# A change to a kernel

A Trainium2 kernel in raw Bass. Each change is traced through the code before it is run; then its result is given, and at the end why.

## The inputs

From the reference program:

~~~python
kernel_name = 'mk_adaln_d1_jaxref_r8_4765b1'
~~~

The reference program's inputs, by name, type and shape:

~~~text
L0_attn_hidden_states: float32 [8, 256, 256]
L0_attn_Wq: float32 [256, 32, 64]
L0_attn_bq: float32 [32, 64]
L0_attn_Wk: float32 [256, 8, 64]
L0_attn_bk: float32 [8, 64]
L0_attn_Wv: float32 [256, 8, 64]
L0_attn_bv: float32 [8, 64]
L0_attn_Wo: float32 [32, 64, 256]
L0_attn_bo: float32 [256]
L0_attn_sinks: float32 [32]
L0_ffn_gate_w: float32 [256, 64]
L0_ffn_bias: float32 [64]
L0_ffn_w_gate: float32 [64, 256, 96]
L0_ffn_w_up: float32 [64, 256, 96]
L0_ffn_w_down: float32 [64, 96, 256]
L0_ffn_ws_gate: float32 [256, 96]
L0_ffn_ws_up: float32 [256, 96]
L0_ffn_ws_down: float32 [96, 256]
L0_c: float32 [8, 256]
L0_wmod: float32 [256, 1536]
~~~

## The kernel

This version passes the check below. Parts that the changes do not touch are left out, as marked.

~~~python
from contextlib import ExitStack
import numpy as np
import concourse.bass as bass
from concourse import mybir
F32, F32R, BF16, U32, I32 = (mybir.dt.float32, mybir.dt.float32r, mybir.dt.bfloat16,
                             mybir.dt.uint32, mybir.dt.int32)
ALU = mybir.AluOpType
ACT = mybir.ActivationFunctionType
AX = mybir.AxisListType
P = 128
B, S, M = 8, 256, 256
H, HKV, D = 32, 8, 64
R = H // HKV
NT = S // P
# ... lines 15 to 21 left out
E, K, F = 64, 6, 96
G, KG = 8, 4
CAP = 2 * (2 * 128 * K // E)
# ... lines 25 to 90 left out
def build(nc, t):
# ... lines 92 to 94 left out
    with ExitStack() as ctx:
# ... lines 96 to 100 left out
        slot_weight = sb("slot_weight", [P, B * NT, K])
# ... lines 102 to 105 left out
        with ExitStack() as c:
            def sa(name, shape, dt=F32):
                return sb(name, shape, dt, c)
            k = dict(
                x=x, ident=ident, slot_index=slot_index, slot_weight=slot_weight,
# ... lines 111 to 128 left out
        experts(nc, t, w, x, ident, slot_index, slot_weight, xbuf, ybuf, mod_dram)
# ... lines 130 to 136 left out
def setup(nc, t, k, late, zero, xbuf, mod_dram):
    with ExitStack() as c:
        def sb(name, shape, dt=F32):
            return c.enter_context(nc.sbuf_tensor(name, shape, dt))
        def sem(name):
            return c.enter_context(nc.semaphore(name))
# ... lines 143 to 160 left out
        small_in, x_in, mod_in = (sem(n) for n in ("small_in", "x_in", "mod_in"))
        w_in = [sem(f"w_in{g}") for g in range(HKV)]
        const_in, zeroed = sem("const_in"), sem("zeroed")
        cond_exp, cond_step, cond_turned, cond_copied = (sem(n) for n in ("cond_exp", "cond_step", "cond_turned", "cond_copied"))
        mod_done, mod_step, mod_out, hi_done, lo_done = (sem(n) for n in ("mod_done", "mod_step", "mod_out", "hi_done", "lo_done"))
        stat_step, std_done, eps_set, neg_done, idr_done = (sem(n) for n in ("stat_step", "std_done", "eps_set", "neg_done", "idr_done"))
# ... lines 167 to 218 left out
        def _(dve):
            link_count = [0]
            def link(ins):
                link_count[0] += 1
                ins.then_inc(cond_step, 1)
# ... lines 224 to 228 left out
            link(nc.vector.tensor_tensor(cond_s[:], cond_e[:], cond[:], ALU.mult))
# ... lines 230 to 244 left out
            nc.vector.tensor_scalar(sign[:], gates, 0.0, 2.0, ALU.is_ge, ALU.mult).then_inc(mod_step, 1)
            nc.vector.scalar_tensor_tensor(size[:], gates, -1.0, gates, ALU.mult, ALU.max).then_inc(mod_step, 1)
# ... lines 247 to 250 left out
            nc.vector.tensor_tensor(gates, size[:], sign[:], ALU.mult).then_inc(mod_step, 2)
# ... lines 252 to 255 left out
            link(nc.vector.tensor_tensor(nwt[:], rstd[:], rstd[:], ALU.mult))
            link(nc.vector.tensor_scalar_add(std[:], mv[:, :, 1], EPS))
            link(nc.vector.tensor_tensor(nwt[:], nwt[:], std[:], ALU.mult))
            link(nc.vector.tensor_scalar(nwt[:], nwt[:], -0.5, 1.5, ALU.mult, ALU.add))
            link(nc.vector.tensor_tensor(rstd[:], rstd[:], nwt[:], ALU.mult))
            link(nc.vector.scalar_tensor_tensor(nmr[:], mv[:, :, 0], -1.0, rstd[:], ALU.mult, ALU.mult))
# ... lines 262 to 285 left out
def attention(nc, t, k, w, late, xbuf, mod_dram):
    x, ident = k["x"], k["ident"]
    tickets = Tickets()
    with ExitStack() as c:
# ... lines 290 to 293 left out
        def sem(name):
            return c.enter_context(nc.semaphore(name))
# ... lines 296 to 349 left out
        match = sb("match", [P, K, E])
        kmiss = sb("kmiss", [P, NT, 8])
        scatter_index = sb("scatter_index", [P, NT, 8], U32)
        has_slot = sb("has_slot", [P, NT, K], BF16)
        any_slot = sb("any_slot", [1, NT, K])
# ... lines 355 to 361 left out
        mod_a_in, mod_b_in, gate_a_in = sem("mod_a_in"), sem("mod_b_in"), sem("gate_a_in")
        preset, h_scaled, h_mult, h_ready, ht_hi_done, ht_ready = (
            sem(n) for n in ("preset", "h_scaled", "h_mult", "h_ready", "ht_hi_done", "ht_ready"))
        proj_done, proj_read, v_read, sin_done, cos_done, roped, qk_hi_done, qk_lo_done, key_again_done = (
            sem(n) for n in ("proj_done", "proj_read", "v_read", "sin_done", "cos_done", "roped", "qk_hi_done", "qk_lo_done", "key_again_done"))
        filled = [sem(f"filled{i}") for i in range(2)]
        drained = [sem(f"drained{i}") for i in range(2)]
        scores_done, row_max_done, neg_max_done, sink_arg_done, probs_done, sink_exp_done = (
            sem(n) for n in ("scores_done", "row_max_done", "neg_max_done", "sink_arg_done", "probs_done", "sink_exp_done"))
        pv_done, denom_done, heads_done, op_done = (sem(n) for n in ("pv_done", "denom_done", "heads_done", "op_done"))
        attn_read, attn_gated, x1_done, norm_step, seed_done, h2_scaled, h2_mult, h2_done = (
            sem(n) for n in ("attn_read", "attn_gated", "x1_done", "norm_step", "seed_done", "h2_scaled", "h2_mult", "h2_done"))
        sg_exp, rs_copied, sg_step, hs_step, shared_gated, x_done = (
            sem(n) for n in ("sg_exp", "rs_copied", "sg_step", "hs_step", "shared_gated", "x_done"))
        route_step, sel_done, pos_copied, scattered, index_done = (
            sem(n) for n in ("route_step", "sel_done", "pos_copied", "scattered", "index_done"))
        slots_flagged, scatters_counted = sem("slots_flagged"), sem("scatters_counted")
# ... lines 379 to 407 left out
        def norm2_modulate(eng, b):
            eng.wait_ge(h2_scaled, 2 * b + 2)
            eng.wait_ge(mod_b_in, 16 * (b + 1))
            eng.tensor_tensor(h2[:], h2[:], mod_b[:, 1:2].to_broadcast((P, NT, M)), ALU.mult).then_inc(h2_mult, 1)
            eng.wait_ge(h2_mult, b + 1)
            eng.tensor_tensor(h2[:], h2[:], mod_b[:, 0:1].to_broadcast((P, NT, M)), ALU.add).then_inc(h2_done, 1)
        @block.sync
        def _(sp):
            def load_a(b):
                sp.dma_start(mod_a[:], mod_dram[bass.ds(b, 1), 0:2].to_broadcast((P, 2, M))).then_inc(mod_a_in, 16)
            def load_gate(b):
                sp.dma_start(gate_a[:], mod_dram[bass.ds(b, 1), 2:3].to_broadcast((P, 1, M))).then_inc(gate_a_in, 16)
            def load_b(b):
                sp.dma_start(mod_b[:], mod_dram[bass.ds(b, 1), 3:6].to_broadcast((P, 3, M))).then_inc(mod_b_in, 16)
# ... lines 422 to 442 left out
        def _(pool):
            def norm_modulate(b):
# ... lines 445 to 449 left out
                nc.gpsimd.tensor_tensor(h_norm[:], h_norm[:], mod_a[:, 1:2].to_broadcast((P, NT, M)), ALU.mult)\
                    .then_inc(h_mult, 1)
                pool.wait_ge(h_mult, b + 1)
                nc.gpsimd.tensor_tensor(h_norm[:], h_norm[:], mod_a[:, 0:1].to_broadcast((P, NT, M)), ALU.add)\
                    .then_inc(h_ready, 2)
            def rope_cos(n, i):
# ... lines 456 to 458 left out
                nc.gpsimd.tensor_tensor(rope_a[:, i].rearrange("p (h d) -> p h d", d=D),
                                        qk_raw[:, i].rearrange("p (h d) -> p h d", d=D),
                                        k["cos"][:, i:i + 1].to_broadcast((P, R + 1, D)), ALU.mult).then_inc(cos_done, 1)
            def rope_add(n, i):
                pool.wait_ge(cos_done, 2 * n + i + 1)
                pool.wait_ge(sin_done, 2 * n + i + 1)
                nc.gpsimd.tensor_tensor(rope_a[:, i], rope_a[:, i], rope_b[:, i], ALU.add).then_inc(roped, 1)
# ... lines 466 to 470 left out
            def residual(b):
                pool.wait_ge(attn_read, b + 1)
                pool.wait_ge(gate_a_in, 16 * (b + 1))
                nc.gpsimd.tensor_tensor(attn[:], attn[:], gate_a[:].to_broadcast((P, NT, M)), ALU.mult)\
                    .then_inc(attn_gated, 1)
                wait_apart(pool, attn_gated, b + 1)
                xb = x[:, bass.ds(b * NT, NT)]
                nc.gpsimd.tensor_tensor(xb, xb, attn[:], ALU.add).then_inc(x1_done, 1)
            def shared_act(b):
                pool.wait_ge(sg_step, 3 * b + 3)
                pool.wait_ge(rs_copied, b + 1)
                nc.gpsimd.tensor_tensor(hs[:], sg[:, :, E:], rs[:, :, E:E + F], ALU.mult).then_inc(hs_step, 1)
                pool.wait_ge(hs_step, 2 * b + 1)
                nc.gpsimd.tensor_tensor(hs[:], hs[:], rs[:, :, E + F:], ALU.mult).then_inc(hs_step, 1)
            def add_shared(b):
                wait_apart(pool, shared_gated, b + 1)
                xb = x[:, bass.ds(b * NT, NT)]
                nc.gpsimd.tensor_tensor(xb, xb, shared[:], ALU.add).then_inc(x_done, 1)
            def scatter_rows(i, j):
                nc.gpsimd.indirect_dma_start(
                    xbuf, bass.IndirectOffsetOnAxis(ap=scatter_index[:, i, j:j + 1], axis=0),
# ... lines 492 to 498 left out
            pairs = [(i, j) for i in range(NT) for j in range(K)]
# ... lines 500 to 533 left out
            def end():
                shared_act(B - 1)
                pool.wait_ge(scatters_counted, 3)
                counts = [pool.value_load(n_scatters[0:1, i:i + 1], min_val=0, max_val=K) for i in range(NT)]
                for i, j in pairs:
                    with pool.If(counts[i] > j):
                        scatter_rows(i, j)
                add_shared(B - 1)
                pool.wait_ge(scattered, 16 * (NT * K * (B - 1) + counts[0] + counts[1]))
            rounds(pool, step, start, end)
        @block.scalar
        def _(act):
# ... lines 546 to 548 left out
            def norm_scale(b):
                if not isinstance(b, int) or b > 0:
                    act.wait_ge(ht_ready, b)
                for i in range(NT):
                    nc.scalar.activation(h_norm[:, i], x[:, bass.ds(b * NT + i, 1)], ACT.Identity,
                                         bias=k["nmr"][:, bass.ds(b * NT + i, 1)],
                                         scale=k["rstd"][:, bass.ds(b * NT + i, 1)]).then_inc(h_scaled, 1)
# ... lines 556 to 569 left out
            def positions_out(section, b, fb):
# ... lines 571 to 576 left out
                act.sem_inc(drained[bank], 1)
# ... lines 578 to 585 left out
            def norm2_scale(b):
                act.wait_ge(norm_step, NORM_STEPS * (b + 1))
                if not isinstance(b, int) or b > 0:
                    act.wait_ge(scattered, 16 * NT * K * b)
                for i in range(NT):
                    nc.scalar.activation(h2[:, i], x[:, bass.ds(b * NT + i, 1)], ACT.Identity,
# ... lines 592 to 656 left out
        def _(dve):
# ... lines 658 to 660 left out
            def ht_low(section, name, b, nb):
# ... lines 662 to 666 left out
                dve.sem_inc(drained[bank], 1)
            def add_bias(n, g, quad, i):
# ... lines 669 to 671 left out
                nc.vector.tensor_tensor(qk_raw[:, i], pj[:, 0:RW], k["bias"][:, g, 0:RW], ALU.add)\
                    .then_inc(proj_read, 1)
                nc.vector.tensor_tensor(v[:, quad, i, 0:D], pj[:, RW:GW], k["bias"][:, g, RW:GW], ALU.add)\
                    .then_inc(v_read, 1)
            def rope_sin(n, i):
# ... lines 677 to 682 left out
                nc.vector.tensor_tensor(b2, q2, sn, ALU.mult).then_inc(sin_done, 1)
# ... lines 684 to 687 left out
            def negate_maxima(n, g, par, i):
                dve.wait_ge(row_max_done, 2 * (2 * n + i) + 2)
                nc.vector.scalar_tensor_tensor(neg_max[:, par, i], row_max[:, par, i], -1.0,
                                               k["neg_sink"][:, g], ALU.mult, ALU.min).then_inc(neg_max_done, 1)
            def sink_exponents(n, g, par):
                dve.wait_ge(neg_max_done, 2 * n + 2)
                nc.vector.tensor_tensor(sink_arg[:, par], neg_max[:, par],
                                        k["sink"][:, g:g + 1].to_broadcast((P, NT, R)), ALU.add)\
                    .then_inc(sink_arg_done, 1)
            def normalise(n, par, i):
# ... lines 698 to 701 left out
                nc.vector.tensor_tensor(d, full[:, :, D:D + 1], sink_exp[:, par, i].unsqueeze(2), ALU.add)\
# ... lines 703 to 706 left out
                nc.vector.tensor_tensor(heads[:, par, i].rearrange("p (h d) -> p h d", d=D), full[:, :, 0:D],
                                        d.to_broadcast((P, R, D)), ALU.mult).then_inc(heads_done, 1)
            def attention_out(b):
# ... lines 710 to 714 left out
                nc.vector.tensor_tensor(attn[:], op[:], k["bo"][:].unsqueeze(1).to_broadcast((P, NT, M)), ALU.add)\
                    .then_inc(attn_read, 1)
            class Chain:
                def __init__(self, semaphore, total):
                    self.semaphore, self.total, self.done = semaphore, total, 0
                def __call__(self, fb, *instructions):
                    for ins in instructions:
                        ins.then_inc(self.semaphore, 1)
# ... lines 723 to 728 left out
            def norm2_stats(b):
# ... lines 730 to 732 left out
                norm(b, *[nc.vector.bn_stats(st2[:, i], x[:, bass.ds(b * NT + i, 1)]) for i in two])
                norm(b, *[nc.vector.bn_aggr(mv2[:, i], st2[:, i]) for i in two])
            def norm2_guess(b):
# ... lines 736 to 738 left out
                norm(b, nc.vector.tensor_scalar(y2[:].bitcast(I32), z2[:].bitcast(I32), -1.0, float(SEED),
                                                ALU.mult, ALU.add))
            def norm2_newton(b):
                norm(b, nc.vector.tensor_tensor(z2[:], y2[:], y2[:], ALU.mult))
                norm(b, nc.vector.scalar_tensor_tensor(z2[:], z2[:], -0.5, var2[:], ALU.mult, ALU.mult))
                norm(b, nc.vector.scalar_tensor_tensor(y2[:], z2[:], 1.5, y2[:], ALU.add, ALU.mult))
            def norm2_shift(b):
                norm(b, nc.vector.scalar_tensor_tensor(nmr2[:], mv2[:, :, 0], -1.0, y2[:], ALU.mult, ALU.mult))
# ... lines 747 to 754 left out
            def release_rs(section, b, fb):
                bank, _, _ = tickets.use(section, "RS", b)
                dve.wait_ge(rs_copied, fb + 1)
                dve.sem_inc(drained[bank], 1)
# ... lines 759 to 761 left out
            def route_bests(fb):
                pick(fb, nc.vector.tensor_tensor(sbias[:], sg[:, :, 0:E], k["r_bias"][:].unsqueeze(1).to_broadcast((P, NT, E)), ALU.add))
                pick(fb, *[nc.vector.max(top2[:, i, g], sbias[:, i, g * 8:g * 8 + 8]) for i in two for g in range(G)])
            def route_groups(fb):
                pick(fb, nc.vector.tensor_tensor(gscore[:, :, 0:G], top2[:, :, :, 0], top2[:, :, :, 1], ALU.add))
# ... lines 767 to 769 left out
            def route_candidates(fb):
                pick(fb, nc.vector.tensor_tensor(gmask[:], grep[:, :, 0:G], gscore[:, :, 0:G], ALU.not_equal))
                pick(fb, nc.vector.tensor_scalar(gneg[:], gmask[:], -1.0, BIG, ALU.add, ALU.mult),
                     nc.vector.tensor_tensor(each(cand), each(sbias), gmask[:].unsqueeze(3).to_broadcast(full), ALU.mult))
                pick(fb, nc.vector.tensor_tensor(each(cand), each(cand), gneg[:].unsqueeze(3).to_broadcast(full), ALU.add))
            def route_experts(fb):
                pick(fb, *[nc.vector.max(etop[:, i], cand[:, i]) for i in two])
                pick(fb, nc.vector.memset(etop[:, :, K:], -BIG))
                pick(fb, *[nc.vector.match_replace(erep[:, i], etop[:, i], cand[:, i], -2.0 * BIG) for i in two])
                pick(fb, nc.vector.tensor_tensor(erep[:], erep[:], cand[:], ALU.not_equal))
                pick(fb, nc.vector.tensor_tensor(each(sel), each(erep), gmask[:].unsqueeze(3).to_broadcast(full), ALU.mult))
                dve.sem_inc(sel_done, 1)
            def route_weights(fb):
                pick(fb, nc.vector.tensor_tensor(weight[:], sg[:, :, 0:E], sel[:], ALU.mult))
                pick(fb, nc.vector.tensor_reduce(wsum[:], weight[:], AX.X, ALU.add))
                pick(fb, nc.vector.reciprocal(wsum[:], wsum[:]))
                pick(fb, nc.vector.scalar_tensor_tensor(weight[:], weight[:], ROUTE_SCALE,
                                                        wsum[:].unsqueeze(2).to_broadcast((P, NT, E)), ALU.mult, ALU.mult))
            def route_slots(fb):
                dve.wait_ge(pos_copied, fb + 1)
                pick(fb, nc.vector.scalar_tensor_tensor(valid[:], pos[:], float(CAP), sel[:], ALU.is_lt, ALU.mult),
                     nc.vector.tensor_tensor(key[:], pos[:], k["slot_base"][:].unsqueeze(1).to_broadcast((P, NT, E)), ALU.add),
                     nc.vector.tensor_tensor(taken[:], taken[:], sel[:, 0], ALU.add))
                pick(fb, nc.vector.tensor_tensor(key[:], key[:], valid[:], ALU.mult),
                     nc.vector.tensor_tensor(weight[:], weight[:], valid[:], ALU.mult),
                     nc.vector.tensor_tensor(taken[:], taken[:], sel[:, 1], ALU.add))
                pick(fb, *[nc.vector.max(ktop[:, i], key[:, i]) for i in two])
            def route_index(fb):
                if not isinstance(fb, int) or fb > 0:
                    dve.wait_ge(scattered, 16 * NT * K * fb)
                pick(fb, nc.vector.tensor_scalar(kmiss[:], ktop[:], 0.0, 1.0e6, ALU.is_equal, ALU.mult))
                pick(fb, nc.vector.scalar_tensor_tensor(kmiss[:], ktop[:], -1.0, kmiss[:], ALU.add, ALU.add))
                pick(fb, nc.vector.tensor_copy(scatter_index[:], kmiss[:]),
                     nc.vector.tensor_copy(k["slot_index"][:, bass.ds(fb * NT, NT)], kmiss[:]))
                dve.sem_inc(index_done, 1)
            def count_scatters():
                nc.vector.tensor_scalar(has_slot[:], kmiss[:, :, 0:K], float(SLOTS), None, ALU.is_lt).then_inc(slots_flagged, 1)
                bank = await_full(dve, "end", "COUNT", 0)
                nc.vector.tensor_scalar(any_slot[:], tb[bank][0:1, 0:NT * K].rearrange("o (i k) -> o i k", i=NT), 0.0, None,
                                        ALU.is_gt).then_inc(scatters_counted, 1)
                dve.wait_ge(scatters_counted, 1)
                dve.sem_inc(drained[bank], 1)
                nc.vector.tensor_reduce(counts_f[:], any_slot[:], AX.X, ALU.add).then_inc(scatters_counted, 1)
                dve.wait_ge(scatters_counted, 2)
                nc.vector.tensor_copy(n_scatters[:], counts_f[:]).then_inc(scatters_counted, 1)
            def route_match(fb, i):
                wide = (P, K, E)
                pick(fb, nc.vector.tensor_tensor(match[:], key[:, i:i + 1].to_broadcast(wide),
                                                 ktop[:, i, 0:K].unsqueeze(2).to_broadcast(wide), ALU.is_equal))
                pick(fb, nc.vector.tensor_tensor(match[:], match[:], weight[:, i:i + 1].to_broadcast(wide), ALU.mult))
                pick(fb, nc.vector.tensor_reduce(k["slot_weight"][:, bass.ds(fb * NT + i, 1)], match[:].unsqueeze(1),
                                                 AX.X, ALU.add))
            def shared_out(section, b, fb):
# ... lines 823 to 825 left out
                nc.vector.tensor_tensor(shared[:], tb[bank][:, :].rearrange("p (i m) -> p i m", i=NT),
                                        mod_b[:, 2:3].to_broadcast((P, NT, M)), ALU.mult).then_inc(shared_gated, 1)
                dve.wait_ge(shared_gated, fb + 1)
                dve.sem_inc(drained[bank], 1)
# ... lines 830 to 931 left out
        def _(pe):
# ... lines 933 to 1126 left out
                pe.wait_ge(preset, 1)
                turn_norm("start", "H", 0, 0)
                for n in range(2):
                    for i in range(NT):
                        project(0, n, n, i)
                for i in range(NT):
                    turn_q("start", f"Q{i}", 0, 0, 0, i)
                turn_k("start", "KT", 0, 0, 0)
                for name in ("Q1", "KT"):
                    await_drained(pe, "start", name, 0)
            def end():
                turn_norm2("end", 0, B - 1)
                router("end", 0)
                turn_shared("end", 0, B - 1)
                shared_down("end", 0)
                positions("end", 0, B - 1)
                pe.wait_ge(slots_flagged, 1)
                bank = claim("end", "COUNT", 0)
                nc.tensor.matmul(tb[bank][0:1, 0:NT * K], k["ones_b"][:, 0:1], has_slot[:].rearrange("p i k -> p (i k)"),
                                 start=True, stop=True).then_inc(filled[bank], 1)
            rounds(pe, step, start, end)
NORM_STEPS = 2 * NT + 3 + 3 * 3 + 1
ROUTE_STEPS = (1 + NT * G) + (1 + NT + 1 + NT) + (1 + 2 + 1) + (NT + 1 + NT + 1 + 1) + 4 \
    + (3 + 3 + NT) + (1 + 1 + 2) + 3 * NT
CHUNK = 4
CS = CHUNK * CAP
RING = 4
NCHUNK = E // CHUNK
HALF = CS // 2
PAIR_ROWS = P // 2
def expert_weights(nc, ctx, base, end):
    w = dict(gate_up=[], down=[],
             gate_up_in=[ctx.enter_context(nc.semaphore(f"gate_up_in{i}")) for i in range(RING)],
             down_in=[ctx.enter_context(nc.semaphore(f"down_in{i}")) for i in range(RING)])
    at = base
    for r in range(RING):
        w["gate_up"].append(nc.alloc_sbuf_tensor_at(f"w_gate_up{r}", [P, 2, CHUNK, KM * F], F32, offset=at))
        at += 2 * CHUNK * KM * F * 4
        w["down"].append(nc.alloc_sbuf_tensor_at(f"w_down{r}", [F, CHUNK, M], F32, offset=at))
        at += CHUNK * M * 4
    assert at <= end
    return w
def load_gate_up(sp, t, w, a, r):
    e = bass.ds(a * CHUNK, CHUNK)
    for u, name in enumerate(("w_gate", "w_up")):
        sp.dma_start(w["gate_up"][r][:, u], t[name].rearrange("e (p k) f -> p e (k f)", k=KM)[:, e])\
            .then_inc(w["gate_up_in"][r], 16)
def load_down(sp, t, w, a, r):
    sp.dma_start(w["down"][r][:], t["w_down"].rearrange("e f m -> f e m")[:, bass.ds(a * CHUNK, CHUNK)])\
        .then_inc(w["down_in"][r], 16)
def experts(nc, t, w, x, ident, slot_index, slot_weight, xbuf, ybuf, mod_dram):
    with ExitStack() as c:
        def sb(name, shape, dt=F32):
            return c.enter_context(nc.sbuf_tensor(name, shape, dt))
        def sem(name):
            return c.enter_context(nc.semaphore(name))
        rows = sb("rows", [HALF, RING, 2, M])
        rows_t = sb("rows_t", [P, 2, KM, CS + PAIR_ROWS - CAP])
        ex = sb("ex", [P, 2, CHUNK // 2, F])
        hid = sb("hid", [P, 2, CHUNK // 2, F])
        hid_t = sb("hid_t", [F, 2, CHUNK // 2, P])
        out_rows = sb("out_rows", [P, 2, CHUNK // 2, M])
        has_slot = sb("all_has_slot", [P, B * NT, K], BF16)
        ones = sb("ones", [P, 1], BF16)
        any_slot = sb("all_any_slot", [1, B * NT, K])
        n_gathers = sb("n_gathers", [1, B * NT])
        n_gathers_i = sb("n_gathers_i", [1, B * NT], I32)
        arrived = sb("arrived", [1, B // 2, 2])
        n_arrivals = sb("n_arrivals", [1, B // 2, 2], I32)
        gathered = sb("gathered", [P, 2, NT, K, M])
        index = sb("index", [P, 2, NT, 8], U32)
        wts = sb("wts", [P, 2, NT, K])
        total = sb("total", [P, 2, NT, M])
        gate = sb("gate", [P, B, M])
        result = sb("result", [P, 2, NT, M])
        pt, pg, ph, pd = ([c.enter_context(nc.psum_tensor(f"{n}{i}", [P, 512], F32)) for i in range(2)]
                          for n in ("pt", "pg", "ph", "pd"))
        rows_in = [sem(f"rows_in{i}") for i in range(RING)]
        turned, turned_out, hidden_done, exp_done, act_step, hid_done, hid_turned, hid_t_done, down_done = (
            sem(n) for n in ("turned", "turned_out", "hidden_done", "exp_done", "act_step", "hid_done", "hid_turned",
                             "hid_t_done", "down_done"))
        out_done, padded, stored = sem("out_done"), sem("padded"), [sem(f"stored{i}") for i in range(2)]
        flagged, counted, count_step = sem("flagged"), sem("counted"), sem("count_step")
        gate_in, cleared, picked, sum_step, result_done = (
            sem(n) for n in ("gate_in", "cleared", "picked", "sum_step", "result_done"))
        gathered_in, written, summed = ([sem(f"{n}{i}") for i in range(2)] for n in ("gathered_in", "written", "summed"))
        block = c.enter_context(nc.Block())
        y_rows = ybuf.rearrange("(e two s) m -> two s e m", two=2, s=CAP)
        x_rows = xbuf.rearrange("(a h s) m -> s a h m", h=2, s=HALF)
        def chunks(eng, step):
            for r in range(RING):
                step(r, r)
            with eng.Fori(1, NCHUNK // RING - 1) as i:
                for r in range(RING):
                    step(i * RING + r, r)
            for r in range(RING):
                step(NCHUNK - RING + r, r)
        def exists(a):
            return not isinstance(a, int) or a < NCHUNK
        def is_first(a, n):
            return isinstance(a, int) and a < n
        @block.sync
        def _(sp):
            def load_rows(a, r):
                sp.dma_start(rows[:, r], x_rows[:, bass.ds(a, 1)]).then_inc(rows_in[r], 16)
            def refill(a, r):
                if exists(a + RING):
                    sp.wait_ge(turned, a + 1)
                    load_rows(a + RING, r)
                    sp.wait_ge(hidden_done, a + 1)
                    load_gate_up(sp, t, w, a + RING, r)
                if not is_first(a, 2) and exists(a - 2 + RING):
                    sp.wait_ge(down_done, a - 1)
                    load_down(sp, t, w, a - 2 + RING, (r - 2) % RING)
            for r in range(RING):
                load_rows(r, r)
            sp.dma_start(gate[:], mod_dram[:, 5].unsqueeze(0).to_broadcast((P, B, M))).then_inc(gate_in, 16)
            chunks(sp, refill)
            out = t["out"].rearrange("(t p) m -> p t m", p=P)
            with sp.Fori(0, B // 2) as i:
                for par in range(2):
                    b = i * 2 + par
                    sp.wait_ge(result_done, b + 1)
                    sp.dma_start(out[:, bass.ds(b * NT, NT)], result[:, par]).then_inc(written[par], 16)
            for par in range(2):
                sp.wait_ge(written[par], 16 * B // 2)
        @block.tensor
        def _(pe):
            pe.wait_ge(flagged, 2)
            nc.tensor.matmul(pd[1][0:1, 0:B * NT * K], ones[:], has_slot[:].rearrange("p n k -> p (n k)"),
                             start=True, stop=True).then_inc(counted, 1)
            def loads(a, r):
                return a // RING + 1 if isinstance(a, int) else (a - r) // RING + 1
            def turn_rows(a, r):
                pe.wait_ge(rows_in[r], 16 * loads(a, r))
                if not is_first(a, 2):
                    pe.wait_ge(turned_out, a - 1)
                for m in range(KM):
                    for h in range(2):
                        src = rows[:, r, h].rearrange("s (p k) -> s k p", k=KM)[:, m]
                        last = nc.tensor.transpose(pt[r % 2][:, m * CS + h * HALF:m * CS + (h + 1) * HALF],
                                                   src, ident[0:HALF, 0:HALF])
                last.then_inc(turned, 1)
            def gate_up(a, r):
                par = r % 2
                pe.wait_ge(w["gate_up_in"][r], 32 * loads(a, r))
                pe.wait_ge(turned_out, a + 1)
                if is_first(a, 1):
                    pe.wait_ge(padded, 1)
                if not is_first(a, 2):
                    pe.wait_ge(hid_done, a - 1)
                for pair in range(CHUNK // 2):
                    for m in range(KM):
                        for q in range(2):
                            e = 2 * pair + q
                            last = nc.tensor.matmul(
                                pg[par][q * PAIR_ROWS:(q + 1) * PAIR_ROWS, pair * 2 * F:(pair + 1) * 2 * F]
                                .rearrange("s (u f) -> s u f", u=2),
                                rows_t[:, par, m, e * CAP:e * CAP + PAIR_ROWS],
                                w["gate_up"][r][:, :, e, m * F:(m + 1) * F],
                                start=(m == 0), stop=(m == KM - 1))
                last.then_inc(hidden_done, 1)
            def turn_hidden(a, r):
                par = r % 2
                pe.wait_ge(hid_done, a + 1)
                if not is_first(a, 2):
                    pe.wait_ge(hid_t_done, a - 1)
                for pair in range(CHUNK // 2):
# ... lines 1295 to 1327 left out
        def _(act):
# ... lines 1329 to 1331 left out
                    act.wait_ge(hidden_done, a - 1)
                nc.scalar.activation(rows_t[:, r % 2, :, 0:CS],
                                     pt[r % 2][:, 0:KM * CS].rearrange("p (k s) -> p k s", k=KM), ACT.Copy).then_inc(turned_out, 1)
            def exp_gate(a, r):
                act.wait_ge(hidden_done, a + 1)
                if not is_first(a, 2):
                    act.wait_ge(hid_done, a - 1)
                gates = pg[r % 2][:, 0:CHUNK * F].rearrange("s (p u f) -> s p u f", u=2, f=F)[:, :, 0]
                nc.scalar.activation(ex[:, r % 2], gates, ACT.Exp, scale=-1.0).then_inc(exp_done, 1)
            def hidden_out(a, r):
                act.wait_ge(hid_turned, a + 1)
                if not is_first(a, 2):
                    act.wait_ge(down_done, a - 1)
                nc.scalar.activation(hid_t[:, r % 2].rearrange("f p s -> f (p s)"), ph[r % 2][0:F, 0:CHUNK // 2 * P],
                                     ACT.Copy).then_inc(hid_t_done, 1)
            def out(a, r):
                par = r % 2
                act.wait_ge(down_done, a + 1)
                if not is_first(a, 2):
                    act.wait_ge(stored[par], stores_before(a, r))
                nc.scalar.activation(out_rows[:, par].rearrange("s p m -> s (p m)"), pd[par][:], ACT.Copy)\
                    .then_inc(out_done, 1)
                act.wait_ge(out_done, a + 1)
                pairs = bass.ds(a * (CHUNK // 2), CHUNK // 2)
                for q in range(2):
                    act.dma_start(y_rows[q, :, pairs], out_rows[q * PAIR_ROWS:q * PAIR_ROWS + CAP, par])\
                        .then_inc(stored[par], 16)
            def step(a, r):
                if exists(a + 2):
                    exp_gate(a + 2, (r + 2) % RING)
                if exists(a + 3):
                    rows_out(a + 3, (r + 3) % RING)
                if exists(a + 1):
                    hidden_out(a + 1, (r + 1) % RING)
                out(a, r)
            for a in range(3):
                rows_out(a, a)
                if a < 2:
                    exp_gate(a, a)
            hidden_out(0, 0)
            chunks(act, step)
        @block.vector
        def _(dve):
            nc.vector.memset(rows_t[:, :, :, CS:], 0.0).then_inc(padded, 1)
            nc.vector.memset(ones[:], 1.0).then_inc(flagged, 1)
            nc.vector.tensor_scalar(has_slot[:], slot_index[:, :, 0:K], float(SLOTS), None, ALU.is_lt).then_inc(flagged, 1)
            dve.wait_ge(counted, 1)
            nc.vector.tensor_scalar(any_slot[:].rearrange("o n k -> o (n k)"), pd[1][0:1, 0:B * NT * K], 0.0, None,
                                    ALU.is_gt).then_inc(count_step, 1)
            dve.wait_ge(count_step, 1)
            nc.vector.tensor_reduce(n_gathers[:], any_slot[:], AX.X, ALU.add).then_inc(count_step, 1)
            dve.wait_ge(count_step, 2)
            nc.vector.tensor_scalar_max(n_gathers[:, 0:2 * NT], n_gathers[:, 0:2 * NT], 1.0).then_inc(count_step, 1)
            dve.wait_ge(count_step, 3)
            nc.vector.tensor_copy(n_gathers_i[:], n_gathers[:]).then_inc(count_step, 1)
            nc.vector.tensor_reduce(arrived[:].rearrange("o i p -> o (i p)"),
                                    n_gathers[:].rearrange("o (b n) -> o b n", n=NT), AX.X, ALU.add).then_inc(count_step, 1)
            for i in range(1, B // 2):
                dve.wait_ge(count_step, 4 + i)
                nc.vector.tensor_tensor(arrived[:, i], arrived[:, i], arrived[:, i - 1], ALU.add).then_inc(count_step, 1)
            dve.wait_ge(count_step, 4 + B // 2)
            nc.vector.tensor_scalar_mul(n_arrivals[:], arrived[:], 16.0).then_inc(count_step, 1)
            dve.wait_ge(count_step, 5 + B // 2)
            def hidden(a, r):
                par = r % 2
                dve.wait_ge(exp_done, a + 1)
                nc.vector.tensor_scalar_add(ex[:, par], ex[:, par], 1.0).then_inc(act_step, 1)
                dve.wait_ge(act_step, 3 * a + 1)
                nc.vector.reciprocal(ex[:, par], ex[:, par]).then_inc(act_step, 1)
                dve.wait_ge(act_step, 3 * a + 2)
                both = pg[par][:, 0:CHUNK * F].rearrange("s (p u f) -> s p u f", u=2, f=F)
                nc.vector.tensor_tensor(ex[:, par], ex[:, par], both[:, :, 0], ALU.mult).then_inc(act_step, 1)
                dve.wait_ge(act_step, 3 * a + 3)
                if not is_first(a, 2):
                    dve.wait_ge(hid_turned, a - 1)
                nc.vector.tensor_tensor(hid[:, par], ex[:, par], both[:, :, 1], ALU.mult).then_inc(hid_done, 1)
            def step(a, r):
                if exists(a + 2):
                    hidden(a + 2, (r + 2) % RING)
            hidden(0, 0)
            hidden(1, 1)
            chunks(dve, step)
            dve.wait_ge(gate_in, 16)
            STEPS = 1 + NT * K + 1
            def combine(b, par, i):
                nc.vector.tensor_copy(wts[:, par], slot_weight[:, bass.ds(b * NT, NT)]).then_inc(sum_step, 1)
# ... lines 1418 to 1432 stand in the diff
                                        ALU.mult).then_inc(sum_step, 1)
                dve.wait_ge(sum_step, STEPS * (b + 1))
                if not isinstance(i, int):
                    dve.wait_ge(written[par], 16 * i)
                nc.vector.tensor_tensor(result[:, par], total[:, par], x[:, bass.ds(b * NT, NT)], ALU.add)\
                    .then_inc(result_done, 1)
            for par in range(2):
                combine(par, par, 0)
            with dve.Fori(1, B // 2) as i:
                for par in range(2):
                    combine(i * 2 + par, par, i)
        @block.gpsimd
        def _(pool):
            nc.gpsimd.memset(gathered[:], 0.0).then_inc(cleared, 1)
            pool.wait_ge(cleared, 1)
            pool.wait_ge(count_step, 4)
            for par in range(2):
                pool.wait_ge(stored[par], 32 * NCHUNK // 2)
            def gather_rows(par, n, j):
                nc.gpsimd.indirect_dma_start(
                    gathered[:, par, n, j], None, ybuf,
                    bass.IndirectOffsetOnAxis(ap=index[:, par, n, j:j + 1], axis=0),
                    bounds_check=SLOTS - 1, oob_is_err=False).then_inc(gathered_in[par], 16)
            def gather(b, par, i):
                if not isinstance(i, int):
                    pool.wait_ge(summed[par], i)
                nc.gpsimd.tensor_copy(index[:, par], slot_index[:, bass.ds(b * NT, NT)]).then_inc(picked, 1)
                wait_alone(pool, picked, b + 1, cleared)
                for n in range(NT):
                    count = pool.value_load(n_gathers_i[0:1, bass.ds(b * NT + n, 1)], min_val=0, max_val=K)
                    if isinstance(i, int):
                        gather_rows(par, n, 0)
                    for j in range(1 if isinstance(i, int) else 0, K):
                        with pool.If(count > j):
                            gather_rows(par, n, j)
            for par in range(2):
                gather(par, par, 0)
            with pool.Fori(1, B // 2) as i:
                for par in range(2):
                    gather(i * 2 + par, par, i)
def constants():
    half = D // 2
    inv = (1.0 / np.float32(150000.0) ** (np.arange(half, dtype=np.float32) * 2.0 / D)).astype(np.float32)
    angle = np.arange(S, dtype=np.float32)[:, None] * inv[None, :]
    scale = np.float32(D ** -0.25)
    cos, sin = np.cos(angle) * scale, np.sin(angle) * scale
    tiles = lambda a: np.ascontiguousarray(a.reshape(NT, P, D).transpose(1, 0, 2)).astype(np.float32)
    i, j = np.arange(P)[:, None], np.arange(P)[None, :]
    mask = np.stack([np.where(P + j - i > WINDOW, NEG, 0.0), np.where(P + i - j > WINDOW, NEG, 0.0)], 1)
    return {
        "cos": tiles(np.concatenate([cos, cos], 1)), "sin": tiles(np.concatenate([-sin, sin], 1)),
        "ident": np.eye(P, dtype=np.float32), "tri": (i < j).astype(np.float32), "mask": mask.astype(np.float32),
        "slot_base": (np.arange(E) * CAP + 1).astype(np.float32)[None, :],
    }
def kernel(**inputs):
    import concourse.bacc as bacc
    from concourse.bass_utils import run_bass_kernel_spmd
    a = {n: np.asarray(v) for n, v in inputs.items()}
    turn = lambda w: np.concatenate([w[..., 0::2], w[..., 1::2]], -1)
    wq = turn(a["L0_attn_Wq"]).reshape(M, HKV, QW)
    wk, wv = turn(a["L0_attn_Wk"]), a["L0_attn_Wv"]
    bq = turn(a["L0_attn_bq"]).reshape(HKV, QW)
    bk, bv = turn(a["L0_attn_bk"]), a["L0_attn_bv"]
    arrays = {
        "x": a["L0_attn_hidden_states"].reshape(B * S, M),
        "wqkv": np.concatenate([wq, wk, wv], -1).transpose(1, 0, 2),
        "bias": np.concatenate([bq, bk, bv], -1).reshape(1, HKV * GW),
        "wo": a["L0_attn_Wo"].reshape(H * D, M), "bo": a["L0_attn_bo"].reshape(1, M),
        "sinks": a["L0_attn_sinks"].reshape(1, H),
        "w_router": np.concatenate([a["L0_ffn_gate_w"], a["L0_ffn_ws_gate"], a["L0_ffn_ws_up"]], -1),
        "ws_down": a["L0_ffn_ws_down"], "r_bias": a["L0_ffn_bias"].reshape(1, E),
        "w_gate": a["L0_ffn_w_gate"], "w_up": a["L0_ffn_w_up"], "w_down": a["L0_ffn_w_down"],
        "c": a["L0_c"], "wmod": a["L0_wmod"],
        **constants(),
    }
    nc = bacc.Bacc("TRN2", target_bir_lowering=False, num_devices=1)
    feed, t = {}, {}
    for name, value in arrays.items():
        value = np.ascontiguousarray(value)
        feed[f"in_{name}"] = value
        t[name] = nc.dram_tensor(f"in_{name}", value.shape, mybir.dt.from_np(value.dtype), kind="ExternalInput").ap()
    t["out"] = nc.dram_tensor("out", [B * S, M], F32, kind="ExternalOutput").ap()
    build(nc, t)
    got = run_bass_kernel_spmd(nc, [feed], core_ids=[0])
    return got.results[0]["out"].reshape(B, S, M)
~~~

## The check

Each version is built for the chip and then run in the instruction-level simulator with its race detector on. The run must end, and the outputs must be finite and agree with the reference within bounds. A version can fail by a data race, a semaphore race, a deadlock, NaN or inf, wrong values, a read of memory that it has not written, or a refusal by the build. The simulator fills memory that was never written with NaN and refuses most reads of bytes that still belong to an earlier tile.

## Change 1, to the kernel above

~~~diff
--- before.py
+++ after.py
@@ -1418,15 +1418,18 @@
                 dve.wait_ge(sum_step, STEPS * b + 1)
                 arrivals = dve.value_load(n_arrivals[0:1, bass.ds(i, 1), par], min_val=16, max_val=16 * NT * K * B)
                 dve.wait_ge(gathered_in[par], arrivals)
+                counts = [dve.value_load(n_gathers_i[0:1, bass.ds(b * NT + n, 1)], min_val=0, max_val=K) for n in range(NT)]
                 for j in range(K):
                     for n in range(NT):
                         out, g, wt = total[:, par, n], gathered[:, par, n, j], wts[:, par, n, j:j + 1]
                         if j == 0:
-                            ins = nc.vector.tensor_scalar(out, g, wt, None, ALU.mult)
-                        else:
+                            nc.vector.tensor_scalar(out, g, wt, None, ALU.mult).then_inc(sum_step, 1)
+                            continue
+                        with dve.If(counts[n] > j):
                             dve.wait_ge(sum_step, STEPS * b + 1 + NT * (j - 1) + n + 1)
-                            ins = nc.vector.scalar_tensor_tensor(out, g, wt, out, ALU.mult, ALU.add)
-                        ins.then_inc(sum_step, 1)
+                            nc.vector.scalar_tensor_tensor(out, g, wt, out, ALU.mult, ALU.add).then_inc(sum_step, 1)
+                        with dve.Else():
+                            dve.sem_inc(sum_step, 1)
                 dve.wait_ge(sum_step, STEPS * b + 1 + NT * K)
                 dve.sem_inc(summed[par], 1)
                 nc.vector.tensor_tensor(total[:, par], total[:, par], gate[:, bass.ds(b, 1)].to_broadcast((P, NT, M)),
~~~

### Trace

1. The diff, in order.
- `counts`: two new `dve.value_load` reads of `n_gathers_i[0, b*NT+n]`, bounded 0..6.
- j == 0: the multiply keeps its `sum_step` increment, then `continue`.
- j >= 1: the wait and multiply-add move under `dve.If(counts[n] > j)`.
- New Else: `dve.sem_inc(sum_step, 1)` with no wait in front.
No new buffer, and no PSUM.

2. Who writes `n_gathers_i` first? The DVE `tensor_copy` increments `count_step`, and the reduce into `arrived` increments it too. The DVE then passes `wait_ge(count_step, 5)` and later `wait_ge(count_step, 5 + B // 2)`, so the bytes have landed long before `combine`. Nothing writes them afterwards. Indices run 0..15, inside [1, 16].

3. Does skipping lose a term? `nc.vector.max` sorts `ktop` in descending order, so slots that exist come first and `any_slot` is monotone in j; the count is the number of leading columns in use. A missing slot has `ktop` 0 and matches keys zeroed by `valid`, whose `weight` was also multiplied by `valid`. Its `slot_weight` is therefore 0 and the skipped add is of zero. The clamp to 1 on the first 2*NT entries changes nothing, because j = 0 is unconditional. The values hold.

4. Totals of `sum_step`: NT = 2, K = 6, STEPS = 14. Batch 0: copy 1, two multiplies, ten If/Else steps of one each, making 13, then the gate multiply, 14. `wait_ge(sum_step, STEPS * b + 1 + NT * K)` is 13 and needs every increment, by either branch. Batch 7 starts at 98 and ends at 112. No deadlock follows from the count, and `summed` and the gate multiply come after all adds.

5. Do the intermediate waits still name a particular instruction? With counts [6, 6], b = 0: multiplies M0 and M1 take the semaphore to 2 and 3. F(1,0) waits for 2, so M0 has finished; F(1,1) waits for 3, so M1 has. All increments come with completions on one FIFO engine. That order holds.

6. With counts [1, 2]: F(1,0) is skipped and `sem_inc` runs. The Trainium skill's PSUM page says that sequencer-only instructions, semaphore operations among them, wait only for earlier engine instructions to be dispatched, not completed. So after the copy (1), M0 (2) and the Else (3), the value 3 can be reached while M1 is in flight. F(1,1) waits for `STEPS*0+1+0+1+1` = 3, passes, and reads `total[:, par, 1]` that M1 is still writing. The VectorE page says that its drain does not make a same-engine read-after-write safe.

7. With counts [4, 2]: F(2,0) waits for 4 and is issued; the Else for (2,1) increments at once. F(3,0) waits for 6, which should mean copy, M0, M1, F(1,0), F(1,1), F(2,0). The Else can stand in for F(2,0). Same fault.

8. Which counts are harmless? Equal counts put all Elses after the last add, and [3, 2] has no later intermediate wait, so only the full wait of step 4 follows. The fault needs counts[1] > counts[0] >= 1, counts[1] >= 2 with counts[0] = 0, or counts[0] >= counts[1] + 2 with counts[0] at least 3.

9. Do such counts occur? CAP = 2*(1536//64) = 48 slots per expert, while 2048 tokens times 6 over 64 experts is 192 each. `taken` accumulates selections batch after batch, so early tiles have count 6 and later ones fall unevenly as experts fill. Uneven pairs over eight batches are likely, though the drawn values do not appear.

10. Elsewhere, printed `sem_inc` calls such as `drained[bank]` after `dve.wait_ge(shared_gated, fb + 1)` follow a wait on the work they announce; the new one follows none. The definition of `dve.Else` is not printed.

11. Ranking: values, totals and the final wait hold. The Else increment on `sum_step`, unordered with engine completions and able to satisfy a later intermediate wait, is the fault expected first, on data with uneven counts. The unordered read of `total` is its consequence. The forecast is a semaphore race, with a pass possible if the counts stay in the harmless shapes.

Verdict before the run: it fails with a semaphore race (chance of passing: 36 in 100).

### Result

The version failed with a data race.

~~~text
RaceCondition: Single-core race (core 0)
READ(total) without proper synchronization with prior op WRITE(total) which is DVE instruction #2104, but this READ is only synchronized with DVE instructions through #2103.
Prior Instruction I-10511 : DVE TensorScalarPtr wait:S[sum_step]>=R[DVE_tmp_10508] out=[dt.float32@total_set+256:[[1024, 128], [1, 256]]] in=[dt.float32@gathered_set+1792:[[6144, 128], [1, 256]], dt.float32@wts_set+7:[[24, 128], [1, 1]], dt.float32@total_set+256:[[1024, 128], [1, 256]]] op0=AluOpType.mult reverse0=False op1=AluOpType.add reverse1=False apply_transpose=False is_tensor_scalar_addr=False is_scalar_tensor_tensor=True is_tensor_tensor_scan=False negate_second_output=False  update:S[sum_step]++1
Current Instruction I-10529 : DVE TensorScalarPtr wait:S[sum_step]>=R[DVE_tmp_10526] out=[dt.float32@total_set+256:[[1024, 128], [1, 256]]] in=[dt.float32@gathered_set+2048:[[6144, 128], [1, 256]], dt.float32@wts_set+8:[[24, 128], [1, 1]], dt.float32@total_set+256:[[1024, 128], [1, 256]]] op0=AluOpType.mult reverse0=False op1=AluOpType.add reverse1=False apply_transpose=False is_tensor_scalar_addr=False is_scalar_tensor_tensor=True is_tensor_tensor_scan=False negate_second_output=False  update:S[sum_step]++1
~~~

## Trying a fix

Step 6's fault, one column later: offsets 256, 1792 and 2048 make I-10511 F(1,1) and I-10529 F(2,1), par 0. The Else of (2,0) can supply awaited count `STEPS * b + 5` before #2104 completes. The Else must first await all `STEPS * b + 1 + NT * j + n` earlier increments.

~~~diff
--- before.py
+++ after.py
@@ -1430,4 +1430,5 @@
                             nc.vector.scalar_tensor_tensor(out, g, wt, out, ALU.mult, ALU.add).then_inc(sum_step, 1)
                         with dve.Else():
+                            dve.wait_ge(sum_step, STEPS * b + 1 + NT * j + n)
                             dve.sem_inc(sum_step, 1)
                 dve.wait_ge(sum_step, STEPS * b + 1 + NT * K)
~~~

Before step (j,n), exactly `STEPS * b + 1 + NT * j + n` increments have been issued, so the new wait can always be met and every Else follows all earlier completions. Hoisting the If's wait would count one too few and leave M1 in flight. Totals stay at 14 per batch. The remaining risk is the detector's view of the later waits across branches, or a fault hidden behind the first; both look small. Chance of passing: 90 in 100.

The patched version passed the check.

The run confirms that the new wait closes the race; it was not run on a chip. The patch cures the fault and keeps the skip. It gives up the sequencer running ahead through an Else, though the next add needs that completion anyway. No other printed line shows the slip. "The Else must first await all" is too strong: a counter per tile would also keep one tile's Else from meeting another's wait.

## Why change 1 failed

The Trainium skill's PSUM page decides it: a sequencer-only increment follows dispatch, not completion. Before the change every `sum_step` increment rode on a completing engine instruction. A chip may be exposed too: the VectorE page measures stale same-engine reads without a semaphore, though not for a full-width add over the tile just written. Whether branch time hides it was not run.

The trace in hindsight. The mechanism was reached; step 11 named the wrong class. It ranked "a semaphore race" first and called "The unordered read of `total`" its consequence, without checking which of the two would be reported. In the printed code every increment and wait of `sum_step` is issued by the DVE, and it is never cleared. What lacked an order was the memory read, a data race by the check's own list.

Steps 6 and 7 used [1, 2] and [4, 2]; the reported pair is most likely [2, 3 or more], which the first condition of step 8 already covers. The recounted waits 2, 3, 4 and 6, the 14 per batch, the 112, the 48 slots and the 192 choices stand. Step 9 judged uneven counts likely, yet 36 was given for a pass. The patched version keeps the 14 per batch of step 4.

To carry over. When an If/Else replaces a completion increment by a sequencer `sem_inc` on a counter shared by several chains, check whether a later wait of another chain can be met by that increment in place of its own producer. If the increments and waits all sit on one engine's compute and sequencer instructions, with no DMA increments, and the counter is never cleared, look for the unordered memory read as the reported fault.
